# A change to a kernel

A Trainium2 kernel in raw Bass. Each change is traced through the code before it is run; then its result is given, and at the end why.

## The inputs

The reference program's inputs, by name, type and shape:

~~~text
L0_attn_hidden_states: float32 [4, 1024, 256]
L0_attn_cons_vec: float32 [16]
L0_attn_Wq: float32 [256, 256]
L0_attn_bq: float32 [256]
L0_attn_Wk: float32 [256, 256]
L0_attn_bk: float32 [256]
L0_attn_Wv: float32 [256, 256]
L0_attn_bv: float32 [256]
L0_attn_cg_W: float32 [256, 16]
L0_attn_cg_b: float32 [16]
L0_attn_am_W: float32 [16, 16]
L0_attn_am_b: float32 [16]
L0_attn_ca_Win: float32 [256, 768]
L0_attn_ca_bin: float32 [768]
L0_attn_ca_Wout: float32 [256, 256]
L0_attn_ca_bout: float32 [256]
L0_attn_mc_Win: float32 [256, 768]
L0_attn_mc_bin: float32 [768]
L0_attn_mc_Wout: float32 [256, 256]
L0_attn_mc_bout: float32 [256]
L0_attn_Wo: float32 [256, 256]
L0_attn_bo: float32 [256]
L0_ffn_router_w: float32 [256, 8]
L0_ffn_router_b: float32 [8]
L0_ffn_we_gate: float32 [8, 256, 256]
L0_ffn_we_up: float32 [8, 256, 256]
L0_ffn_we_down: float32 [8, 256, 256]
L1_attn_Wq: float32 [256, 256]
L1_attn_Wk: float32 [256, 256]
L1_attn_Wv: float32 [256, 256]
L1_attn_Wo: float32 [256, 256]
L1_attn_alpha_raw: float32 [1, 16, 1, 1]
L1_attn_beta_raw: float32 [1, 16, 1, 1]
L1_ffn_gate_w: float32 [16, 256]
L1_ffn_Wg: float32 [16, 1024, 256]
L1_ffn_Wu: float32 [16, 1024, 256]
L1_ffn_Wd: float32 [16, 256, 1024]
L1_ffn_Sg: float32 [512, 256]
L1_ffn_Su: float32 [512, 256]
L1_ffn_Sd: float32 [256, 512]
~~~

## The kernel

This version passes the check below. Parts that the changes do not touch are left out, as marked.

~~~python
import concourse.bass as bass
from concourse import mybir
from contextlib import ExitStack
F32 = mybir.dt.float32
BF16 = mybir.dt.bfloat16
I32 = mybir.dt.int32
ALU = mybir.AluOpType
ACT = mybir.ActivationFunctionType
AX = mybir.AxisListType
P = 128
B, T, D = 4, 1024, 256
N = B * T
# ... lines 13 to 16 left out
H16, HD16 = 16, 16
# ... lines 18 to 21 left out
CAUSAL_W = 0.7
# ... lines 23 to 29 left out
        self.sem, self.names, self.n, self.at = sem, list(names), len(names), 0
        self.index = {x: k for k, x in enumerate(self.names)}
    def start(self, eng):
        eng.sem_inc(self.sem, self.n)
    def value(self, i, name, back=0):
        return (i + (1 - back)) * self.n + (self.index[name] + 1)
    def wait(self, eng, i, name, back=0, alone=False):
        eng.wait_ge(self.sem, self.value(i, name, back))
        if alone:
            apart(eng, self.passed)
    def done(self, ins, name):
        self.turn(name)
        return ins.then_inc(self.sem, 1)
# ... lines 43 to 47 left out
        self.at = (self.at + 1) % self.n
class Count:
    def __init__(self, sem):
        self.sem, self.base = sem, 0
    def wait(self, eng, value):
        eng.wait_ge(self.sem, self.base + value)
    def up(self, ins, by=1):
        return ins.then_inc(self.sem, by)
    def start(self, eng, by):
        eng.sem_inc(self.sem, by)
class Moves:
    def __init__(self, sem, n=1, credit=1):
        self.sem, self.n, self.credit = sem, n, credit
    def start(self, eng):
        eng.sem_inc(self.sem, 16 * self.n)
    def wait(self, eng, i, back=0):
        eng.wait_ge(self.sem, (i + (1 + self.credit - back)) * (16 * self.n))
    def done(self, dma):
        return dma.then_inc(self.sem, 16)
class Stage:
    def __init__(self, nc, ctx, name, scr):
        self.nc, self.ctx, self.name = nc, ctx, name
        self.passed, self.lent, self.sems = scr["passed"], scr["lent"], []
    def sb(self, name, shape, dt=F32):
        return self.ctx.enter_context(self.nc.sbuf_tensor(f"{self.name}_{name}", shape, dt))
    def ps(self, name, shape, dt=F32):
        return self.ctx.enter_context(self.nc.psum_tensor(f"{self.name}_{name}", shape, dt))
    def kept(self, name):
        return self.nc.alloc_semaphore(f"{self.name}_{name}")
    def sem(self, name):
        sem = self.lent["free"].pop(0) if self.lent["free"] else self.kept(name)
        self.sems.append(sem)
        return sem
    def steps(self, name, names):
        return Steps(self.sem(name), names, self.passed)
# ... lines 83 to 108 left out
def fill_identity(nc, pool, ident, made, before=0):
# ... lines 110 to 114 left out
    last = full
    for c, part in enumerate(parts):
        steps.done(nc.vector.tensor_copy(part, last), (*job, "part", c))
# ... lines 118 to 129 left out
def project_hidden(nc, io, scr):
    with ExitStack() as ctx:
        st = Stage(nc, ctx, "proj", scr)
        T_KINDS = ("mod", "q", "k", "q2", "k2")
        PARTS = {"q": 3, "k": 3}
# ... lines 135 to 145 left out
        part = {x: st.sb(x + "_part", [P, KD, n, CH], BF16) for x, n in PARTS.items()}
        rest = st.sb("rest", [P, CH])
        v1, v2 = st.sb("v1", [P, TT, H16, 32]), st.sb("v2", [P, TT, D])
        BANKS = 7
        bank = [st.ps(f"bank{i}", [P, CH]) for i in range(BANKS)]
# ... lines 151 to 154 left out
        dve_names = []
# ... lines 156 to 158 left out
        mm = st.steps("mm", jobs)
        act_s = st.steps("act", [x for x in jobs if x[1] in on_act])
        dve_s = st.steps("dve", dve_names)
        emptied = lambda job: act_s if job[1] in on_act else dve_s
        loaded = [st.moves(f"loaded{j}", credit=0, kept=True) for j in range(2)]
        stored = {x: st.moves(f"stored_{x}", n) for x, n in {"q": KD, "k": KD, "v": 2}.items()}
        stored |= {(x, j): st.moves(f"stored_{x}{j}") for x in WHOLE for j in range(2)}
        s_w, s_modps, s_modb = st.sem("weights"), st.sem("modps"), st.sem("modb")
# ... lines 167 to 283 left out
def quad_attention(nc, scr, name, parts_q, parts_k, v, out):
# ... lines 285 to 291 left out
    with ExitStack() as ctx:
        st = Stage(nc, ctx, name, scr)
        SLOTS, NPROBS, RING = 3, 4, 3
# ... lines 295 to 297 left out
        ident = st.sb("ident", [P, P], BF16)
        probs = [[st.sb(f"probs{s}{i}", [P, 2, CH]) for i in range(2)] for s in range(NPROBS)]
# ... lines 300 to 304 left out
        sums, rec = st.sb("sums", [P, 16]), st.sb("rec", [P, 16])
# ... lines 306 to 310 left out
        s_made, s_set = st.sem("made"), st.sem("set")
# ... lines 312 to 382 left out
                    last = nc.tensor.matmul(ring[bank_of["turn", h]][:, t * P:(t + 1) * P], shift[h % 2][:, t, :], ident[:], start=True, stop=True)
# ... lines 384 to 537 left out
def pair_attention(nc, scr, name, q, k, v, out):
    PAIRS, KT, HALF = B * 2, T // P, 2
# ... lines 540 to 544 left out
    with ExitStack() as ctx:
        st = Stage(nc, ctx, name, scr)
        SLOTS = 3
# ... lines 548 to 550 left out
        ident = st.sb("ident", [P, P], BF16)
        ones, ones16 = st.sb("ones", [P, 64]), st.sb("ones16", [P, P], BF16)
        NPROBS = 4
        probs = [st.sb(f"probs{s}", [P, 2, CH]) for s in range(NPROBS)]
# ... lines 555 to 559 left out
        got, sums, inv = st.sb("got", [P, CH]), st.sb("sums", [P, CH]), st.sb("inv", [P, CH])
# ... lines 561 to 566 left out
        s_made, s_set = st.sem("made"), st.sem("set")
# ... lines 568 to 770 left out
def mix_and_project(nc, io, scr):
    with ExitStack() as ctx:
        st = Stage(nc, ctx, "mix", scr)
# ... lines 774 to 783 left out
        BANKS = 8
        bank = [st.ps(f"bank{i}", [P, CH]) for i in range(BANKS)]
        kinds = [(x, m) for x in ("mix", "q", "k") for m in range(KD)] + [("v", t) for t in range(TT)]
        jobs = [(j, *x) for j in range(2) for x in kinds]
        dve_names = []
        for j, kind, m in jobs:
            dve_names += [(j, kind, m)] * (kind in ("mix", "v"))
        mm = st.steps("mm", jobs)
        act_s = st.steps("act", [x for x in jobs if x[1] != "v"])
        dve_s = st.steps("dve", dve_names)
        emptied = lambda job: dve_s if job[1] == "v" else act_s
        loaded = [st.moves(f"loaded{j}", 2, credit=0, kept=True) for j in range(2)]
        stored = {"v": st.moves("stored_v"), "mix": st.moves("stored_mix", 1)}
        stored |= {(x, j): st.moves(f"stored_{x}{j}") for x in WHOLE for j in range(2)}
        s_w, s_b = st.sem("weights"), st.sem("bias")
# ... lines 799 to 890 left out
def norm_names(j, tiles=TT):
    return [(j, "stats", t) for t in range(tiles)] + [(j, "aggr", t) for t in range(tiles)] + [(j, "eps"), (j, "inverse")]\
        + [(j, "normed", t) for t in range(tiles)]
def norm_start(nc, dve, dve_s, i, j, y, stats, mv, var, tiles=TT, summed=True):
# ... lines 895 to 903 left out
def norm_end(nc, dve, dve_s, act_s, i, j, y, mv, std, inv, out, tiles=TT):
# ... lines 905 to 910 left out
def meta_output(nc, io, scr):
    with ExitStack() as ctx:
        st = Stage(nc, ctx, "close", scr)
        w = {x: st.sb("w_" + x, [P, KD, D]) for x in ("mix", "out")}
        b_mix, b_scaled, b_out = st.sb("b_mix", [P, KD]), st.sb("b_scaled", [P, KD]), st.sb("b_out", [P, D])
        ident, wr = st.sb("ident", [P, P]), st.sb("wr", [P, KD, NE8])
# ... lines 917 to 923 left out
        new, newT = st.sb("new", [P, TT, D]), [st.sb(f"newT{j}", [P, KD, CH]) for j in range(2)]
        stats, mv = st.sb("stats", [P, TT, 6]), st.sb("mv", [P, TT, 2])
        var, std, inv = st.sb("var", [P, TT]), st.sb("std", [P, TT]), st.sb("inv", [P, TT])
        BANKS = 8
        bank = [st.ps(f"bank{i}", [P, CH]) for i in range(BANKS)]
        kinds = [("mix", m) for m in range(KD)] + [("router", 0)] + [("out", t) for t in range(TT)] + [("turn", m) for m in range(KD)]
        jobs = [(j, *x_) for j in range(2) for x_ in kinds]
        mm = st.steps("mm", jobs)
        act_names, dve_names = [], []
# ... lines 933 to 935 left out
        act_s, dve_s = st.steps("act", act_names), st.steps("dve", dve_names)
        pool_s = st.steps("pool", [(j, t) for j in range(2) for t in range(TT)])
        taken = lambda job: (dve_s, (job[0], "summed", job[2])) if job[1] == "out" else (act_s, job)
        loaded = [st.moves(f"loaded{j}", 3, credit=0, kept=True) for j in range(2)]
        stored = st.moves("stored")
        s_w, s_b, s_made, s_last = st.sem("weights"), st.sem("bias"), st.sem("made"), st.sem("last_router")
# ... lines 942 to 1064 left out
def routed_experts(nc, io, scr):
    E, W = NE8, 2 * D
    NONE = 3e38
    G8 = 8
    with ExitStack() as ctx:
        st = Stage(nc, ctx, "top2", scr)
        wgu, wd = st.sb("wgu", [P, KD, E, W]), st.sb("wd", [P, KD, E, D])
        br, ident = st.sb("br", [P, E]), st.sb("ident", [P, P])
        full = lambda n, dt=F32: st.sb(n, [P, NT32, E], dt)
        each = lambda n, dt=F32: st.sb(n, [P, 2, NT32], dt)
# ... lines 1075 to 1080 left out
        cnt, tiles, begin = (st.sb(n, [P, E]) for n in ("cnt", "tiles", "begin"))
# ... lines 1082 to 1087 left out
        row, spare = st.sb("row", [P, 1]), st.sb("spare", [P, NTILES])
# ... lines 1089 to 1104 left out
        xps, ups, yps = ([st.ps(f"{n}{k}", [P, CH]) for k in range(2)] for n in ("xps", "ups", "yps"))
        hps = st.ps("hps", [P, CH])
        s_in, s_w, s_made, c_ = st.sem("in"), st.sem("weights"), st.sem("made"), st.sem("chain")
# ... lines 1108 to 1126 left out
        def _(pool):
            G = nc.gpsimd
# ... lines 1129 to 1341 left out
def add_routed(nc, io, scr):
    with ExitStack() as ctx:
        st = Stage(nc, ctx, "blend", scr)
        ident, shares = st.sb("ident", [P, P]), st.sb("shares", [P, 2, NT32])
        x, ya, yb = ([st.sb(f"{n}{j}", [P, TT, D]) for j in range(2)] for n in ("x", "ya", "yb"))
        part, y = st.sb("part", [P, TT, D]), st.sb("y", [P, TT, D])
        new, newT = st.sb("new", [P, TT, D]), st.sb("newT", [P, KD, CH])
        stats, mv = st.sb("stats", [P, TT, 6]), st.sb("mv", [P, TT, 2])
        var, std, inv = st.sb("var", [P, TT]), st.sb("std", [P, TT]), st.sb("inv", [P, TT])
        bank = [[st.ps(f"bank{j}{m}", [P, CH]) for m in range(KD)] for j in range(2)]
        jobs = [(j, "turn", m) for j in range(2) for m in range(KD)]
        dve_names, act_names = [], []
# ... lines 1354 to 1356 left out
        mm, act_s, dve_s = st.steps("mm", jobs), st.steps("act", act_names), st.steps("dve", dve_names)
        loaded = [st.moves(f"loaded{j}", 3) for j in range(2)]
        stored, storedT = st.moves("stored"), st.moves("storedT")
        s_in, s_made = st.sem("in"), st.sem("made")
# ... lines 1361 to 1389 left out
        def _(act):
# ... lines 1391 to 1393 left out
            with act.Fori(0, NCH // 2) as i:
                for j in range(2):
# ... lines 1396 to 1400 left out
                    for m in range(KD):
                        mm.wait(act, i, (j, "turn", m))
                        act_s.done(nc.scalar.activation(newT[:, m, :], bank[j][m][:], ACT.Copy), (j, "turn", m))
                    act_s.wait(act, i, (j, "turn", KD - 1))
# ... lines 1405 to 1408 left out
        def _(dve):
# ... lines 1410 to 1412 left out
            with dve.Fori(0, NCH // 2) as i:
                for j in range(2):
# ... lines 1415 to 1418 left out
                    for t in range(TT):
                        dve_s.wait(dve, i, (j, "first", t))
                        dve_s.done(V.scalar_tensor_tensor(y[:, t, :], yb[j][:, t, :], share(1, t), part[:, t, :], ALU.mult, ALU.add), (j, "summed", t))
                    norm_start(nc, dve, dve_s, i, j, y, stats, mv, var)
                    stored.wait(dve, 2 * i + j, back=1)
                    mm.wait(dve, i, (1 - j, "turn", KD - 1), back=1 - j)
                    norm_end(nc, dve, dve_s, act_s, i, j, y, mv, std, inv, new)
HH = 2
HP = H16 // HH
C64 = 64
NC64 = T // C64
SUB = 16
GROUP = P * SUB
GB = GROUP // T
def every_16th(a):
    return a.rearrange("p (s x) -> p x s", x=SUB)
def memory_projections(nc, io, scr):
    with ExitStack() as ctx:
        st = Stage(nc, ctx, "mproj", scr)
        wq, wkv = st.sb("wq", [P, KD, D]), st.sb("wkv", [P, KD, 2 * D])
        ident = st.sb("ident", [P, P])
# ... lines 1440 to 1446 left out
        S = st.sb("S", [P, HH, SUB, HP * HD16])
# ... lines 1448 to 1450 left out
        bank = [st.ps(f"bank{i}", [P, CH]) for i in range(8)]
# ... lines 1452 to 1458 left out
        mm = st.steps("mm", jobs)
# ... lines 1460 to 1468 left out
        dve_names = []
# ... lines 1470 to 1476 left out
        act_s, dve_s = st.steps("act", act_names), st.steps("dve", dve_names)
        pool_s = st.steps("pool", [("far", n) for n in range(len(far))] + [(x, i) for i in range(SUB - 1, 0, -1) for x in ("share", "rows")])
        PARTS = ((0, 0, HP), (1, 0, HP // 2), (1, HP // 2, HP))
        loaded = st.moves("loaded", credit=0, kept=True)
        stored = {x: st.moves("stored_" + x, HH if x in ("v", "s") else 1) for x in ("q", "v", "kT", "s")}
        s_w, s_made, s_alpha = st.sem("weights"), st.sem("made"), st.sem("alpha")
# ... lines 1483 to 1486 left out
        def _(sp):
# ... lines 1488 to 1490 left out
            with sp.Fori(0, N // GROUP) as g:
# ... lines 1492 to 1498 left out
                act_s.wait(sp, g, ("kT", HH - 1, QUADS - 1))
# ... lines 1500 to 1601 left out
        def _(dve):
# ... lines 1603 to 1608 left out
            with dve.Fori(0, N // GROUP) as g:
                for c in range(QUADS):
# ... lines 1611 to 1614 left out
                    act_s.wait(dve, g, ("sqrt", c))
# ... lines 1616 to 1619 left out
                    if c == 0:
                        mm.wait(dve, g, ("kT", HH - 1, QUADS - 1), back=1)
# ... lines 1622 to 1630 left out
                for n, (f, e) in enumerate(zip(far, near)):
# ... lines 1632 to 1635 left out
                    pool_s.wait(dve, g, ("far", n))
# ... lines 1637 to 1646 left out
                for i in range(SUB - 1, 0, -1):
                    for part in range(2):
                        if i + 1 < SUB:
                            dve_s.wait(dve, g, ("rows", i + 1, part))
                        dve_s.done(share(nc.vector, own[part], i, PARTS[part]), ("share", i, part))
                    for part in range(2):
                        dve_s.wait(dve, g, ("share", i, part))
                        dve_s.done(add(nc.vector, own[part], i, PARTS[part]), ("rows", i, part))
def fill_blocks(nc, pool, blocks, made, before):
    G = nc.gpsimd
    G.memset(blocks, 1.0).then_inc(made, 1)
    pool.wait_ge(made, before + 1)
    G.affine_select(out=blocks, in_=blocks, compare_op=ALU.is_ge, fill=0.0, base=0, pattern=[[-HD16, HP]], channel_multiplier=1).then_inc(made, 1)
    pool.wait_ge(made, before + 2)
    G.affine_select(out=blocks, in_=blocks, compare_op=ALU.is_ge, fill=0.0, base=HD16 - 1, pattern=[[HD16, HP]], channel_multiplier=-1).then_inc(made, 1)
def memory_steps(nc, io, scr):
    SPC = C64 // SUB
    W = 32
    with ExitStack() as ctx:
        st = Stage(nc, ctx, "steps", scr)
        two = lambda n, s: [st.sb(f"{n}{j}", s) for j in range(2)]
        kT = two("kT", [P, HH, B, C64])
        v, s_ = two("v", [P, SPC, D]), two("s", [P, SPC, D])
        raw, gates = st.sb("raw", [P, HH]), st.sb("gates", [P, HH])
        beta, beta_row = st.sb("beta", [P, H16]), st.sb("beta_row", [P, D])
# ... lines 1672 to 1693 stand in the diff
        block = st.block()
        @block.sync
        def _(sp):
            load_all(sp, [(raw[:], column(io["m_alpha16"])), (beta[:], io["m_beta"].partition_broadcast(P))], s_w)
# ... lines 1698 to 1703 stand in the diff
                    for to, src in ((v, "v4"), (s_, "s4")):
                        loaded[j].done(sp.dma_start(to[j][W * b:W * b + SUB], scr[src][toks, :].rearrange("(s r) n -> r s n", r=SUB)))
                for half in range(HH):
                    loaded[j].done(sp.dma_start(kT[j][:, half], scr["kT"][half * P:(half + 1) * P, :]
                                                .rearrange("p (b t) -> p b t", b=B)[:, :, bass.ds(c * C64, C64)]))
            with sp.Fori(0, NC64 // 2) as i:
                for j in range(2):
# ... lines 1711 to 1719 stand in the diff
        def _(pool):
            fill_blocks(nc, pool, blocks[:], s_made, 0)
            pool.wait_ge(s_gate, 3)
            nc.gpsimd.tensor_scalar(beta_row[:].rearrange("p (h d) -> p h d", d=HD16), beta[:].unsqueeze(2).broadcast_to([P, H16, HD16]),
                                    2.0, None, ALU.mult).then_inc(s_gate, 1)
            pool.wait_ge(s_gate, 4)
            pool_s.start(pool)
            with pool.Fori(0, NC64 // 2) as i:
# ... lines 1728 to 1731 left out
        def _(act):
            act.wait_ge(s_w, 32)
            nc.scalar.activation(gates[:], raw[:], ACT.Sigmoid).then_inc(s_gate, 1)
            nc.scalar.activation(beta[:], beta[:], ACT.Sigmoid).then_inc(s_gate, 1)
            act.wait_ge(s_gate, 3)
            act_s.start(act)
            with act.Fori(0, NC64 // 2) as i:
                for j in range(2):
                    loaded[j].wait(act, i)
# ... lines 1741 to 1758 stand in the diff
                    if u == 0:
                        act_s.wait(pe, i, f"kT{j}")
                    dve_s.wait(pe, i, (jb, ub, "N", 0), back)
                    mm.done(from_memories(i, j, u, 0), (j, u, "Y", 0))
                    dve_s.wait(pe, i, (jb, ub, "U", 1), back)
                    mm.done(to_memories(jb, ub, 1), (j, u, "N", 1))
                    dve_s.wait(pe, i, (j, u, "U", 0))
                    mm.done(to_memories(j, u, 0), (j, u, "N", 0))
                    dve_s.wait(pe, i, (j, u, "N", 1))
                    mm.done(from_memories(i, j, u, 1), (j, u, "Y", 1))
        @block.vector
        def _(dve):
            V = nc.vector
            for a in (*v, *s_, *U, *Nb):
                last = V.memset(a[:], 0.0)
            last.then_inc(s_zero, 1)
            dve.wait_ge(s_gate, 1)
            V.tensor_scalar(gates[:], gates[:], -0.5, None, ALU.mult).then_inc(s_gate, 1)
            dve.wait_ge(s_made, 3)
            V.tensor_copy(mask[:], blocks[:].unsqueeze(2).broadcast_to([P, HP, HD16])).then_inc(s_made, 1)
            dve.wait_ge(s_made, 4)
            dve.wait_ge(s_zero, 1)
            dve_s.start(dve)
            masks = mask[:].rearrange("p h d -> p (h d)").unsqueeze(1).broadcast_to([P, B, HP * HD16])
            def make_U(i, j, u, half):
                mm.wait(dve, i, (j, u, "Y", half))
                for b in range(B):
# ... lines 1786 to 1809 stand in the diff
    MEM_W = 0.1
    SCALE = float(HD16) ** -0.5
    NEG = -3e38
    PAIRS = H16 // 2
    with ExitStack() as ctx:
        st = Stage(nc, ctx, "chunk", scr)
# ... lines 1816 to 1831 stand in the diff
        mx, sums, rec = (two(n, [P, H16]) for n in ("mx", "sums", "rec"))
        probsT = two("probsT", [P, PAIRS, P])
        ctxT = two("ctxT", [P, HH, P])
        y, new = st.sb("y", [P, J, D]), st.sb("new", [P, J, D])
        newT = each("newT", [P, KD, P])
        stats, mv = st.sb("stats", [P, J, 6]), st.sb("mv", [P, J, 2])
        var, std, inv = st.sb("var", [P, J]), st.sb("std", [P, J]), st.sb("inv", [P, J])
        scores = st.ps("scores", [P, H16, C64])
        turned = st.ps("turned", [P, PAIRS, P])
        ctxps = [st.ps(f"ctx{h}", [P, P]) for h in range(HH)]
        shared = st.ps("out_and_new_turned", [P, D + KD * P])
        outps, newps = shared[:, 0:D], shared[:, D:].rearrange("p (k n) -> p k n", k=KD)
        memps = st.ps("mem_turned", [P, 2, HH, P])
        def order(first, later):
            names = []
            for j in range(J + 1):
                names += [(j, x) for x in first] * (j < J) + [(j - 1, x) for x in later] * (j > 0)
            return names
        alone = lambda x: [(j, x) for j in range(J)]
        pe_order = order(["scores", "mem"], []) + order(["turn"], ["ctx", "out"]) + alone("newT")
        act_order = order(["mem"], ["probs"]) + order(["probsT"], ["ctxT"]) + [(0, "sqrt")] + alone("newT")
# ... lines 1853 to 1859 stand in the diff
        s_w, s_made, s_zero = st.sem("weights"), st.sem("made"), st.sem("zero")
        block = st.block()
        @block.sync
        def _(sp):
            load_all(sp, [(wo[:], rows(io["m_WoT"]))], s_w)
            sp.wait_ge(s_zero, 1)
            for s in loaded:
                s.start(sp)
            with sp.Fori(0, B) as b:
                with sp.Fori(0, T // P // J) as ii:
                    i = b * (T // P // J) + ii
                    for j in range(J):
                        toks = bass.ds((J * i + j) * P, P)
                        dve_s.wait(sp, i, (0, "summed", j), back=1)
# ... lines 1874 to 1881 stand in the diff
                                              scr["v4"][bass.ds((J * i + j) * P + c * C64, C64), :]
                                              .rearrange("t (r a d) -> a t r d", a=2, d=HD16)[a]))
                        assert len(moves) == NL
                        for dst, src in moves:
                            loaded[j].done(sp.dma_start(dst, src))
        @block.gpsimd
        def _(pool):
            fill_identity(nc, pool, ident[:], s_made)
            G = nc.gpsimd
            fill_blocks(nc, pool, blocks[:], s_made, 2)
            G.memset(causal[:], 0.0).then_inc(s_made, 1)
            for c in range(2):
                pool.wait_ge(s_made, 6 + c)
# ... lines 1895 to 1902 stand in the diff
                    loaded[j].wait(pool, i)
                    mm.wait(pool, i, ((j - 2) % J, "scores"), back=(j < 2))
                    for c in range(2):
                        for h in range(HH):
# ... lines 1907 to 1922 stand in the diff
                    o, back = (j - 1) % J, j == 0
                    if step == "scores":
                        pool_s.wait(pe, i, (j, "kexp"))
                        dve_s.wait(pe, i, (o, "s1"), back)
                        for c in range(2):
                            for h in range(HH):
                                last = nc.tensor.matmul(scores[c * C64:(c + 1) * C64, h * HP:(h + 1) * HP, :].rearrange("p h k -> p (h k)"),
# ... lines 1930 to 1940 stand in the diff
                        for r in range(PAIRS):
                            last = nc.tensor.transpose(turned[:, r, :], normed[j][:, 2 * r:2 * r + 2, :].rearrange("p a k -> p (a k)"), ident[:])
                    if step == "ctx":
                        act_s.wait(pe, i, (o, "ctxT") if j else (j, "probsT"))
                        for c in range(2):
                            toks = slice(c * C64, (c + 1) * C64)
                            for h in range(HH):
                                nc.tensor.matmul(ctxps[h][:, toks], mturn[j][:, c, h, :], qT[j][:, h, toks], start=True, stop=False)
                                for r in range(PAIRS // HH):
                                    last = nc.tensor.matmul(ctxps[h][32 * r:32 * r + 32, toks], val[j][c][:, h * (PAIRS // HH) + r, :],
                                                            probsT[j][:, h * (PAIRS // HH) + r, toks], start=False, stop=True)
                    if step == "out":
                        act_s.wait(pe, i, (j, "ctxT"))
                        if j:
                            dve_s.wait(pe, i, (0, "summed", o))
                        else:
                            act_s.wait(pe, i, (J - 1, "newT"), back=1)
                        for kd in range(KD):
                            last = nc.tensor.matmul(outps, ctxT[j][:, kd, :], wo[:, kd, :], start=(kd == 0), stop=(kd == KD - 1))
                    if step == "newT":
                        dve_s.wait(pe, i, (0, "normed", j))
                        if j:
                            act_s.wait(pe, i, (o, "newT"))
                        for m in range(KD):
                            last = nc.tensor.transpose(newps[:, m, :], new[:, j, m * P:(m + 1) * P], ident[:])
                    mm.done(last, (j, step))
        @block.scalar
        def _(act):
            act_s.start(act)
            stored.start(act)
            storedT.start(act)
            with act.Fori(0, N // P // J) as i:
# ... lines 1973 to 1979 stand in the diff
                    if step == "probsT":
                        mm.wait(act, i, (j, "turn"))
                        ins = nc.scalar.activation(probsT[j][:], turned[:], ACT.Copy)
                    if step == "ctxT":
                        mm.wait(act, i, (j, "ctx"))
                        for h in range(HH):
                            ins = nc.scalar.activation(ctxT[j][:, h, :], ctxps[h][:], ACT.Copy)
                    if step == "sqrt":
                        dve_s.wait(act, i, (0, "eps"))
                        ins = nc.scalar.activation(std[:], var[:], ACT.Sqrt)
                    if step == "newT":
                        mm.wait(act, i, (j, "newT"))
                        storedT.wait(act, i, back=1)
                        ins = nc.scalar.activation(newT[j][:], newps, ACT.Copy)
                    act_s.done(ins, (j, step))
                    if step == "newT":
                        act_s.wait(act, i, (j, "newT"))
                        toks = bass.ds((J * i + j) * P, P)
                        storedT.done(act.dma_start(rows(scr["x3T"])[:, :, toks], newT[j][:]))
                stored.done(act.dma_start(scr["x3"][bass.ts(i, J * P), :].rearrange("(t p) n -> p t n", p=P), new[:]))
            stored.wait(act, N // P // J - 1)
            storedT.wait(act, N // P // J - 1)
        @block.vector
        def _(dve):
            V = nc.vector
            for j in range(J):
# ... lines 2006 to 2012 stand in the diff
                for j, step in order(first, later):
                    o2, back2 = (j - 2) % J, j < 2
                    if step == "s1":
                        mm.wait(dve, i, (j, "scores"))
                        ins = V.tensor_tensor(s1[j][:], scores[:], causal[:].unsqueeze(1).broadcast_to([P, H16, C64]), ALU.add)
                    if step == "mx":
                        dve_s.wait(dve, i, (j, "s1"))
                        ins = V.tensor_reduce(mx[j][:], s1[j][:], AX.X, ALU.max)
                    if step == "s2":
                        dve_s.wait(dve, i, (j, "mx"))
                        act_s.wait(dve, i, (o2, "probs"), back2)
                        ins = V.tensor_tensor(s2[j][:], s1[j][:], heads(mx[j]), ALU.subtract)
                    if step == "sums":
                        act_s.wait(dve, i, (j, "probs"))
                        ins = V.tensor_reduce(sums[j][:], probs[j][:], AX.X, ALU.add)
                    if step == "rec":
                        dve_s.wait(dve, i, (j, "sums"))
                        ins = V.reciprocal(rec[j][:], sums[j][:])
                    if step == "normed":
                        dve_s.wait(dve, i, (j, "rec"))
                        mm.wait(dve, i, (j, "turn"), back=1)
                        ins = V.tensor_tensor(normed[j][:], probs[j][:], heads(rec[j]), ALU.mult)
# ... lines 2035 to 2041 left out
                mm.wait(dve, i, (J - 1, "newT"), back=1)
# ... lines 2043 to 2049 left out
def shared_expert_and_choice(nc, io, scr):
    F = NT * NE
    VALS = 5
    FT = FS // P
# ... lines 2054 to 2057 left out
    with ExitStack() as ctx:
        st = Stage(nc, ctx, "choose", scr)
# ... lines 2060 to 2071 left out
        part = [full(f"part{c}", BF16) for c in range(3)]
# ... lines 2073 to 2086 left out
        two = lambda n, s: [st.sb(f"{n}{j}", s) for j in range(2)]
        gel, up, h, down = two("gelu", [P, CH]), two("up", [P, CH]), st.sb("h", [P, FT, CH]), two("down", [P, D])
        bank = {k: [st.ps(f"{k}{j}", [P, CH]) for j in range(2)] for k in ("g", "u", "d")}
        mm, act_s = st.steps("mm_shared", JOBS), st.steps("act_shared", JOBS)
        pool_s = st.steps("pool_shared", [("h", f) for f in range(FT)] + [("y", t) for t in range(TT)])
        loaded, stored = st.moves("loaded_x"), st.moves("stored_y")
        s_w, s_xT, s_router = st.sem("weights"), st.sem("loaded_xT"), st.sem("router")
        two_before = lambda kind, m, n: ((kind, (m - 2) % n), m < 2)
        c_ = st.sem("chain")
        s_st, s_made, s_mm, s_ex = st.sem("stored"), st.sem("made"), st.sem("mm"), st.sem("ex")
# ... lines 2097 to 2118 left out
        def _(pool):
            G = nc.gpsimd
# ... lines 2121 to 2158 left out
        def _(pe):
# ... lines 2160 to 2203 left out
            for t in range(NT):
                shared(NCH - 1, JOBS[t // 2:t // 2 + 1] if t % 2 == 0 else [])
                pe.wait_ge(s_hot, t + 1)
                for e in range(NE):
                    last = nc.tensor.matmul(slots[:, e, :], hot[t % 2][:, e, :], B_[:, t, e, :], start=(t == 0 and e == 0), stop=(t == NT - 1),
                                            skip_group_check=True)
# ... lines 2210 to 2297 left out
def chosen_experts(nc, io, scr):
    FT = FE // P
    with ExitStack() as ctx:
        st = Stage(nc, ctx, "expert", scr)
# ... lines 2302 to 2304 left out
        ident = st.sb("ident", [P, P])
# ... lines 2306 to 2312 left out
        bank = [st.ps(f"bank{i}", [P, CAP]) for i in range(8)]
# ... lines 2314 to 2321 left out
        mm = st.steps("mm", jobs)
        act_s = st.steps("act", [x for x in jobs if x[1] in ("g", "turn")])
        dve_s = st.steps("dve", [x for x in jobs if x[1] in ("u", "d")])
# ... lines 2325 to 2330 left out
        s_in, s_made = st.sem("in"), st.sem("made")
# ... lines 2332 to 2347 left out
        def _(pool):
            G = nc.gpsimd
# ... lines 2350 to 2441 left out
        st = Stage(nc, ctx, "final", scr)
# ... lines 2443 to 2446 left out
        dve_s = st.steps("dve", [x for j in range(2) for x in norm_names(j)])
        act_s = st.steps("act", [(j, "sqrt") for j in range(2)])
        loaded = [st.moves(f"loaded{j}") for j in range(2)]
        stored = [st.moves(f"stored{j}") for j in range(2)]
# ... lines 2451 to 2482 left out
def build(nc, io):
    def d(name, shape, dt=F32):
        return nc.dram_tensor("scratch_" + name, shape, dt, kind="Internal").ap()
    by_head, by_feature, by_token = (B * D, T), (D, N), (N, D)
    scr = {n + "_part": d(n + "_part", (c, *by_head), BF16) for n, c in (("q", 3), ("k", 3))}
    scr |= {n: d(n, by_head) for n in ("q2", "k2", "q3", "k3", "ctx1", "ctx2", "ctx3", "mixed")}
    scr |= {"v1": d("v1", (N, H16 * 32))}
    scr |= {"y2": d("y2", (2 * N + NTILES * P, D)), "shares": d("shares", (P, 2, NT32))}
# ... lines 2491 to 2497 stand in the diff
    passed = ctx.enter_context(nc.semaphore("passed"))
    scr |= {"passed": passed, "lent": {"free": [], "resting": []}}
    scr["logits"] = ctx.enter_context(nc.sbuf_tensor("router_logits", [P, NT32 + TT, NE8], F32))
    project_hidden(nc, io, scr)
# ... lines 2502 to 2542 left out
~~~

## The check

Each version is built for the chip and then run in the instruction-level simulator with its race detector on. The run must end, and the outputs must be finite and agree with the reference within bounds. A version can fail by a data race, a semaphore race, a deadlock, NaN or inf, wrong values, a read of memory that it has not written, or a refusal by the build. The simulator fills memory that was never written with NaN and refuses most reads of bytes that still belong to an earlier tile. The race detector takes semaphore waits and drains, with what follows from them, as order. Queue order serves between TensorE's matmuls and transposes, except in the row-tile case below; on another engine it does not order a compute instruction's write after an earlier compute instruction's read, whatever the distance. It also counts as data races, when nothing orders them, two engines on one PSUM bank and 32-partition quadrant, reads included; two matmuls from different row tiles of one tiling mode into one bank and quadrant; and two Pool instructions in which different Q7 cores both read or both write the same 16 partitions, the cores being counted from each operand's start partition. A wait on an engine's compute instruction covers its earlier compute instructions. Most reads of SBUF or PSUM bytes last written under another tensor's name are refused, padding included.

## Change 1, to the kernel above

~~~diff
--- before.py
+++ after.py
@@ -1672,22 +1672,20 @@
         blocks = st.sb("blocks", [P, HP])
         mask = st.sb("mask", [P, HP, HD16])
         Nb = two("N", [P, B, HP * HD16])
-        masked = two("masked", [P, B, HP * HD16])
         U = two("U", [P, B, HP * HD16])
-        snap = two("snap", [P, B, HH, HD16])
+        snap = two("snap", [P, HH, B, HP * HD16])
         yps = [st.ps(f"yps{j}", [P, HP * HD16]) for j in range(HH)]
         nps = [st.ps(f"nps{j}", [P, B, HP * HD16]) for j in range(HH)]
-        s_w, s_made, s_gate, s_zero = st.sem("raw"), st.sem("made"), st.sem("gates"), st.sem("zeroed")
+        s_w, s_made, s_gate, s_zero, s_clear = (st.sem(n) for n in ("raw", "made", "gates", "zeroed", "memories_cleared"))
         steps = [(j, u) for j in range(2) for u in range(SPC)]
         before = lambda j, u: (steps[steps.index((j, u)) - 1], (j, u) == (0, 0))
         mm = st.steps("mm", [(*s, x, h) for s in steps for x, h in (("Y", 0), ("N", 1), ("N", 0), ("Y", 1))])
         dve_names = []
         for s in steps:
-            dve_names += [(*s, "U", 0), (*s, "masked", 1), (*s, "N", 1)] + [("snap", s[0])] * (s[1] == 0)
-            dve_names += [(*s, "masked", 0), (*s, "N", 0), (*s, "U", 1)]
+            dve_names += [(*s, "U", 0), (*s, "N", 1), (*s, "N", 0), (*s, "U", 1)]
         dve_s = st.steps("dve", dve_names)
         pool_s = st.steps("pool", ["v0", "v1"])
-        act_s = st.steps("act", ["kT0", "kT1"])
+        act_s = st.steps("act", [x for j in range(2) for x in (f"kT{j}", ("snap", j, 0), ("snap", j, 1))])
         ROWS, KEYS = 2 * B, HH
         loaded = [st.moves(f"loaded{j}", ROWS + KEYS) for j in range(2)]
         stored = [st.moves(f"stored{j}") for j in range(2)]
@@ -1698,6 +1696,7 @@
             for s in (*stored, *loaded):
                 s.start(sp)
             sp.wait_ge(s_zero, 1)
+            sp.wait_ge(s_clear, 1)
             def load(c, j):
                 for b in range(B):
                     toks = bass.ds(c * C64 + b * T, C64)
@@ -1711,9 +1710,9 @@
                     mm.wait(sp, i, (1 - j, 0, "N", 1), back=1 - j)
                     load(2 * i + j, j)
                 for j in range(2):
-                    dve_s.wait(sp, i, ("snap", j))
+                    act_s.wait(sp, i, ("snap", j, 1), alone=True)
                     stored[j].done(sp.dma_start(scr["M"][bass.ds(2 * i + j, 1)].rearrange("c p n -> (c p) n"),
-                                                snap[j][:].rearrange("p b h d -> p (b h d)")))
+                                                snap[j][:].rearrange("p h b n -> p (h b n)")))
             for s in stored:
                 s.wait(sp, NC64 // 2 - 1)
         @block.gpsimd
@@ -1741,18 +1740,26 @@
                     for half in range(HH):
                         last = nc.scalar.mul(kT[j][:, half], kT[j][:, half], gates[:, half:half + 1])
                     act_s.done(last, f"kT{j}")
+                    stored[j].wait(act, i, back=1)
+                    dve_s.wait(act, i, (1 - j, SPC - 1, "N", 0), back=1 - j)
+                    act_s.done(nc.scalar.activation(snap[j][:, 0], Nb[0][:], ACT.Copy), ("snap", j, 0))
+                    dve_s.wait(act, i, (j, 0, "N", 1))
+                    act_s.done(nc.scalar.activation(snap[j][:, 1], Nb[1][:], ACT.Copy), ("snap", j, 1))
         @block.tensor
         def _(pe):
-            mm.start(pe)
             pe.wait_ge(s_zero, 1)
             def from_memories(i, j, u, half):
                 for b in range(B):
                     last = nc.tensor.matmul(yps[half][W * b:W * b + SUB, :], kT[j][:, half, b, u * SUB:(u + 1) * SUB], Nb[half][:, b, :],
                                             start=True, stop=True)
                 return last
-            def to_memories(j, u, half):
+            def to_memories(j, u, half, start=False):
                 return nc.tensor.matmul(nps[half][:].rearrange("p b n -> p (b n)"), s_[j][:, u, half * P:(half + 1) * P],
-                                        U[half][:].rearrange("p b n -> p (b n)"), start=True, stop=True)
+                                        U[half][:].rearrange("p b n -> p (b n)"), start=start, stop=True, skip_group_check=True)
+            for half in range(HH):
+                last = to_memories(0, 0, half, start=True)
+            last.then_inc(s_clear, 1)
+            mm.start(pe)
             with pe.Fori(0, NC64 // 2) as i:
                 for j, u in steps:
                     (jb, ub), back = before(j, u)
@@ -1786,24 +1793,18 @@
                     r = slice(W * b, W * b + SUB)
                     last = V.tensor_tensor(U[half][r, b, :], yps[half][r, :], v[j][r, u, half * P:(half + 1) * P], ALU.add)
                 dve_s.done(last, (j, u, "U", half))
-            def add_to_memories(i, j, u, half):
+            def own_blocks(i, j, u, half):
                 mm.wait(dve, i, (j, u, "N", half))
-                dve_s.done(V.tensor_tensor(masked[half][:], nps[half][:], masks, ALU.mult), (j, u, "masked", half))
-                dve_s.wait(dve, i, (j, u, "masked", half))
-                dve_s.done(V.tensor_tensor(Nb[half][:], Nb[half][:], masked[half][:], ALU.add), (j, u, "N", half))
+                if u == half:
+                    act_s.wait(dve, i, ("snap", j, half))
+                dve_s.done(V.tensor_tensor(Nb[half][:], nps[half][:], masks, ALU.mult), (j, u, "N", half))
             with dve.Fori(0, NC64 // 2) as i:
                 for j, u in steps:
                     if u == 0:
                         pool_s.wait(dve, i, f"v{j}")
                     make_U(i, j, u, 0)
-                    add_to_memories(i, j, u, 1)
-                    if u == 0:
-                        dve_s.wait(dve, i, (j, u, "N", 1))
-                        stored[j].wait(dve, i, back=1)
-                        for half in range(HH):
-                            last = V.tensor_reduce(snap[j][:, :, half, :], Nb[half][:].rearrange("p b (h d) -> p b d h", d=HD16), AX.X, ALU.add)
-                        dve_s.done(last, ("snap", j))
-                    add_to_memories(i, j, u, 0)
+                    own_blocks(i, j, u, 1)
+                    own_blocks(i, j, u, 0)
                     make_U(i, j, u, 1)
 def chunk_attention(nc, io, scr):
     J = 4
@@ -1816,16 +1817,14 @@
         wo = st.sb("wo", [P, KD, D])
         ident = st.sb("ident", [P, P])
         blocks = st.sb("blocks", [P, HP])
-        blocksm = st.sb("blocksm", [P, HP])
         causal = st.sb("causal", [P, C64])
         two = lambda n, s: [st.sb(f"{n}{j}", s) for j in range(2)] * (J // 2)
         each = lambda n, s: [st.sb(f"{n}{j}", s) for j in range(J)]
         qT, kT = each("qT", [P, HH, P]), each("kT", [P, HH, P])
-        mem = each("mem", [P, 2, HH, HD16])
+        mem = each("mem", [P, 2, HH, P])
         val = [[st.sb(f"val{j}{c}", [P, PAIRS, 32]) for c in range(2)] for j in range(J)]
         x = each("x", [P, D])
         kexp = two("kexp", [P, 2, HH, HP, C64])
-        mexp = two("mexp", [P, 2, HH, HP, HD16])
         mturn = each("mturn", [P, 2, HH, P])
         s1, s2, probs = (two(n, [P, H16, C64]) for n in ("s1", "s2", "probs"))
         normed = each("pnorm", [P, H16, C64])
@@ -1853,7 +1852,7 @@
         first, later = ("s1", "mx", "s2"), ("sums", "rec", "normed")
         mm, act_s = st.steps("mm", pe_order), st.steps("act", act_order)
         dve_s = st.steps("dve", order(first, later) + [(0, "summed", j) for j in range(J)] + norm_names(0, J))
-        pool_s = st.steps("pool", order(["kexp", "mexp"], []))
+        pool_s = st.steps("pool", order(["kexp"], []))
         NL = 5 + 4
         loaded = [st.moves(f"loaded{j}", NL, credit=1) for j in range(J)]
         stored, storedT = st.moves("stored"), st.moves("storedT", J)
@@ -1874,8 +1873,8 @@
                         moves = [(qT[j][:], rows(scr["q4T"])[:, :, toks]), (kT[j][:], rows(scr["kT"])[:, :, toks]), (x[j][:], scr["x2"][toks, :])]
                         for c in range(2):
                             moves.append((mem[j][:, c], scr["M"].rearrange("c p n -> (c p) n")
-                                          [bass.ds((2 * J * ii + (2 * j + c)) * P, P), bass.ds(b * (HH * HD16), HH * HD16)]
-                                          .rearrange("p (h d) -> p h d", h=HH)))
+                                          [bass.ds((2 * J * ii + (2 * j + c)) * P, P), :]
+                                          .rearrange("p (h n) -> p h n", h=HH)[:, :, bass.ds(b * P, P)]))
                         for c in range(2):
                             for a in range(2):
                                 moves.append((val[j][c][a * C64:(a + 1) * C64, :, a * HD16:(a + 1) * HD16],
@@ -1895,8 +1894,6 @@
                 half = causal[c * C64:(c + 1) * C64, :]
                 G.affine_select(out=half, in_=half, compare_op=ALU.is_ge, fill=NEG, base=0, pattern=[[-1, C64]], channel_multiplier=1).then_inc(s_made, 1)
             pool.wait_ge(s_made, 8)
-            G.tensor_scalar(blocksm[:], blocks[:], MEM_W, None, ALU.mult).then_inc(s_made, 1)
-            pool.wait_ge(s_made, 9)
             pool_s.start(pool)
             with pool.Fori(0, N // P // J) as i:
                 for j in range(J):
@@ -1907,16 +1904,10 @@
                             ins = G.tensor_tensor(kexp[j][:, c, h], kT[j][:, h, c * C64:(c + 1) * C64].unsqueeze(1).broadcast_to([P, HP, C64]),
                                                   blocks[:].unsqueeze(2).broadcast_to([P, HP, C64]), ALU.mult)
                     pool_s.done(ins, (j, "kexp"))
-                    mm.wait(pool, i, ((j - 2) % J, "mem"), back=(j < 2))
-                    for c in range(2):
-                        for h in range(HH):
-                            ins = G.tensor_tensor(mexp[j][:, c, h], mem[j][:, c, h, :].unsqueeze(1).broadcast_to([P, HP, HD16]),
-                                                  blocksm[:].unsqueeze(2).broadcast_to([P, HP, HD16]), ALU.mult)
-                    pool_s.done(ins, (j, "mexp"))
         @block.tensor
         def _(pe):
             pe.wait_ge(s_w, 16)
-            pe.wait_ge(s_made, 9)
+            pe.wait_ge(s_made, 8)
             mm.start(pe)
             with pe.Fori(0, N // P // J) as i:
                 for j, step in pe_order:
@@ -1930,11 +1921,10 @@
                                                         qT[j][:, h, c * C64:(c + 1) * C64], kexp[j][:, c, h].rearrange("p h k -> p (h k)"),
                                                         start=True, stop=True)
                     if step == "mem":
-                        pool_s.wait(pe, i, (j, "mexp"))
                         act_s.wait(pe, i, (o, "mem"), back)
                         for c in range(2):
                             for h in range(HH):
-                                last = nc.tensor.transpose(memps[:, c, h, :], mexp[j][:, c, h].rearrange("p h d -> p (h d)"), ident[:])
+                                last = nc.tensor.transpose(memps[:, c, h, :], mem[j][:, c, h, :], ident[:])
                     if step == "turn":
                         dve_s.wait(pe, i, (j, "normed"))
                         act_s.wait(pe, i, (o, "probsT"), back)
@@ -1973,7 +1963,7 @@
                 for j, step in act_order:
                     if step == "mem":
                         mm.wait(act, i, (j, "mem"))
-                        ins = nc.scalar.activation(mturn[j][:], memps[:], ACT.Copy)
+                        ins = nc.scalar.activation(mturn[j][:], memps[:], ACT.Copy, scale=MEM_W)
                     if step == "probs":
                         dve_s.wait(act, i, (j, "s2"))
                         ins = nc.scalar.activation(probs[j][:], s2[j][:], ACT.Exp, scale=SCALE)
@@ -2006,7 +1996,7 @@
                 for c in range(2):
                     ins = V.memset(val[j][c][:], 0.0)
             ins.then_inc(s_zero, 1)
-            dve.wait_ge(s_made, 9)
+            dve.wait_ge(s_made, 8)
             dve_s.start(dve)
             heads = lambda a: a[:].unsqueeze(2).broadcast_to([P, H16, C64])
             with dve.Fori(0, N // P // J) as i:
@@ -2491,7 +2481,7 @@
     scr |= {n: d(n, by_feature) for n in ("x2T", "x3T", "q4T")}
     scr |= {n: d(n, by_token) for n in ("x1", "x2", "x3", "v2", "v3", "v4", "s4", "acc")}
     scr |= {n: d(n, by_feature) for n in ("kT",)}
-    scr |= {"M": d("M", (NC64, P, B * HH * HD16))}
+    scr |= {"M": d("M", (NC64, P, HH * B * P))}
     scr |= {"turned": d("turned", (4 * CH,)), "sums": d("sums", (4 * CH,))}
     scr |= {"idx": d("idx", (P, NE, CT), I32), "wts": d("wts", (P, NE, CT))}
     ctx = ExitStack()
~~~

### Trace

1. Hunks in order.
 - memory_steps, declarations: `masked` goes. `snap` becomes `[P, HH, B, HP * HD16]`. A semaphore `s_clear` is added. `dve_names` becomes U0, N1, N0, U1 per step. `act_s` gains two snap names per j.
 - SP prologue: a wait on `s_clear`.
 - SP store: waits `("snap", j, 1)` on `act_s` with `alone=True`; the source is the wide snap.
 - ACT: two copies of `Nb` into `snap` per j.
 - PE: `to_memories` defaults to start=False; two start=True matmuls run first; `mm.start` moves after them.
 - DVE: `own_blocks` writes `nps * masks` straight to `Nb`; the reduce is gone.
 - chunk_attention: `blocksm` and `mexp` go; `mem` is `[P, 2, HH, P]`; the M load is re-indexed; `s_made` thresholds go 9 to 8; the PE transposes `mem`; ACT scales by `MEM_W`.
 - build: M is `(NC64, P, HH * B * P)`.

2. PSUM accumulation. Each `nps[half]` is 4*128 = 512 fp32, one full bank. Does every start=False matmul find its bits set and a known base? The preliminary `to_memories(0, 0, half, start=True)` covers 128 partitions and 512 columns. It multiplies `s_[0]` by `U[half]`, both zeroed by `V.memset(a[:], 0.0)`, behind `pe.wait_ge(s_zero, 1)`. The result is 0 with all bits set. The Trainium skill's PSUM page says that only TensorE instructions change the bits, so VectorE reads leave them alone, and that, among plain matmuls, only a start in the same bank and quadrant clears them. The starts in this stage go to `yps`, and a 2 KiB `nps` tile that fits one bank leaves no room in it for `yps`. The sums persist. `skip_group_check=True` is passed for the reopened group.

3. Values. Before, Nb gained mask*delta at each step; now Nb = mask*(sum of deltas), which is the same quantity. First trip, (0,0,"N",1): `to_memories(1, 3, 1)` uses zero U[1] and zero `s_[1]`, adding 0. Unmasked cross-head sums over 16 chunks of 4 steps stay finite, so the zero mask makes no NaN.

4. Can the first DMA overwrite `s_[0]` under the preliminary matmul? `load(0, 0)` is behind `sp.wait_ge(s_clear, 1)`, incremented by the second matmul itself. Matmuls complete in order, so both are covered. `s_[1]` is loaded after mm (0,0,"N",1), the last reader of its zeros. U[0] is first written after mm (0,0,"Y",0), which is later on the PE than the preliminary matmuls.

5. PE against DVE on `nps`. N1 of a step waits on DVE (jb,ub,"U",1), which follows that step's N1 and N0 reads. N0 waits on (j,u,"U",0), after the previous N0 read. DVE reads only after `mm.wait(... "N", half)`. Neither bank is shared in time. For yps, Y0 waits on the previous N0 and Y1 on the current N1; both follow the earlier U read of that bank.

6. `Nb` hazards. DVE writes Nb[1] after mm N1, which follows the previous Y1, the PE reader. It writes Nb[0] after mm N0, following Y0. DVE write after DVE write is tied through the PE: Y0 waits for DVE N0, Y1 waits for DVE N1, and the next mm wait comes later. The multiply has one PSUM input and one SBUF input, with an fp32 SBUF output, which is legal.

7. ACT snapshots against DVE. For j=0, trip i, snap(0,0) waits (1,3,"N",0) of trip i-1. At i=0 that is a value no greater than n, met by `dve_s.start(dve)`, which stands after `dve.wait_ge(s_zero, 1)`; the zeroed Nb is ordered. For j=1 it waits (0,3,"N",0) of the same trip. The next writer of Nb[0] is (j,0,"N",0); with u == half == 0 it waits for snap(j,0). snap(j,1) waits (j,0,"N",1), and the next writer of Nb[1] is (j,1,"N",1), where u == half == 1 puts the wait. Both halves show the state at chunk start, as the old reduce did.

8. snap reuse and store. ACT waits `stored[j]` with back=1: (0+1)*16 = 16 at i=0 from the start; 80 at i=4, meaning stores 0..3; 128 at i=7. Store i is issued only after snap(j,1) of trip i, so one DMA per semaphore is in flight. SP's wait on snap(j,1) covers snap(j,0), an earlier ACT instruction. The final wait, (7+2)*16 = 144, matches 16 + 8*16. What `apart` does under `alone=True` is in left-out lines; only its call is printed.

9. Is there a cycle? Trip i: SP loads j=0, and loads j=1 after mm (0,0,"N",1). That matmul needs kT0, issued by ACT before any snap wait. ACT then waits for DVE (0,0,"N",1), which has no snap wait of its own. DVE N0 waits snap(0,0), already possible. PE (1,0,"Y",0) needs kT1, which ACT issues after snap(0,1), itself met. SP's snap(1,1) wait needs (1,0,"N",1) and nothing later on DVE. The next load of j=0 needs mm (1,0,"N",1). The chain moves forward with no loop. In the middle and last trips the shape is the same.

10. Order checks in `turn`: ACT issues kT0, snap00, snap01, kT1, snap10, snap11, as listed. DVE issues U0, N1, N0, U1, as listed. PE's preliminary matmuls bypass `mm.done`. The Pool loop body, lines 1728 to 1731, is left out and unchanged.

11. Shapes through DRAM. snap flattens to 2*4*128 = 1024 columns; M has 1024. The load takes rows of chunk 8*ii + 2*j + c, at most 8+6+1 = 15 of 16, splits 1024 as h=2, n=512, and slices b*128..+128, giving [128, 2, 128] for `mem[j][:, c]`. Column order within b is (head, d), what `mexp` produced. Two runtime offsets were present before as well; now the second is taken after the rearrange.

12. The removed PE wait on `mexp`: who orders the load of `mem[j]` before the transpose? `pe_order` has (j,"scores") just before (j,"mem"). scores waits `pool_s` (j,"kexp"), and Pool had done `loaded[j].wait(pool, i)` for all NL = 9 moves (3+2+4). Covered. Reload: SP waits the previous (0,"summed",j). The body of summed is left out; it consumes the out step, which the PE runs after all mem steps.

13. Pool and thresholds. kexp[j] reuse still waits on scores of j-2, two buffers. `s_made`: 2 from identity, 3 from blocks, 1 memset, 2 selects = 8. PE, DVE and Pool wait 8. `blocksm` has no printed reader left.

14. ACT `Copy, scale=MEM_W`: the Trainium skill's ScalarE page gives func(scale*in+bias), so mturn = 0.1*N transposed, as before. `memps` guards are the unchanged act and mm "mem" waits. Writing mturn in the next trip waits for mm mem, after the previous ctx. The transpose is fp32 128x128 into fp32 PSUM, legal.

15. Space: steps grows by 7 KiB and loses 4; chunk grows by 7 KiB and loses about 4, its listed tiles being near 118 KiB. No concern arises.

16. Weighing. No fault is found. The riskiest new access is ACT's read of Nb[1] against the next DVE overwrite, closed by `if u == half: act_s.wait(dve, i, ("snap", j, half))`. Next is the persistent PSUM sum, closed by the start=True pair and `s_clear`. Residual doubt lies in the unseen `apart` and the handling of the reopened group. The forecast is a pass.

Verdict before the run: it passes the check (chance of passing: 87 in 100).

### Result

The version passed the check.

## Why change 1 passed

A near version failed with a data race:

~~~text
PsumBankConflict: PSUM bank conflict (core 0): PE WRITE(steps_nps0) and the earlier PE WRITE(steps_nps0) both use PSUM bank 2, partitions 0-31, and nothing orders them: the earlier instruction is PE instruction #6919 and engine PE is only synchronized with PE instructions through #6918. PSUM collision: two Tensor Engine matmuls from different row tiles (stationary operands at SBUF partitions 0 and 32, tiling mode 32x128) write the same PSUM bank quadrant (partitions 0-127 and 0-127) without ordering. The PE array runs different row tiles of one tiling mode concurrently; on trn2 this is NRT error 1004 (PSUM_COLLISION) at 4 or more fp32 columns per matmul and silently wrong sums at 1-2 columns [cut]
~~~

From that version to this one (the hunks that bear on the fault; 12 others are left out):

~~~diff
--- before.py
+++ after.py
@@ -1672,21 +1671,20 @@
         beta, beta_row = st.sb("beta", [P, H16]), st.sb("beta_row", [P, D])
         blocks = st.sb("blocks", [P, HP])
-        mask, part = st.sb("mask", [P, HP, HD16]), st.sb("part", [P, HP, HD16])
+        mask = st.sb("mask", [P, HP, HD16])
         Nb = two("N", [P, B, HP * HD16])
-        U = two("U", [P, HP * HD16])
+        U = two("U", [P, B, HP * HD16])
         snap = two("snap", [P, HH, B, HP * HD16])
         yps = [st.ps(f"yps{j}", [P, HP * HD16]) for j in range(HH)]
         nps = [st.ps(f"nps{j}", [P, B, HP * HD16]) for j in range(HH)]
-        mps = [st.ps(f"mps{j}", [P, B, HP * HD16]) for j in range(HH)]
-        s_w, s_made, s_gate, s_zero = st.sem("raw"), st.sem("made"), st.sem("gates"), st.sem("zeroed")
+        s_w, s_made, s_gate, s_zero, s_clear = (st.sem(n) for n in ("raw", "made", "gates", "zeroed", "memories_cleared"))
         steps = [(j, u) for j in range(2) for u in range(SPC)]
         before = lambda j, u: (steps[steps.index((j, u)) - 1], (j, u) == (0, 0))
-        mm = st.steps("mm", [(*s, x, h) for s in steps for x, h in (("Y", 0), ("N", 1), ("M", 1), ("N", 0), ("Y", 1), ("M", 0))])
+        mm = st.steps("mm", [(*s, x, h) for s in steps for x, h in (("Y", 0), ("N", 1), ("N", 0), ("Y", 1))])
         dve_names = []
         for s in steps:
-            dve_names += [(*s, "U", 0), (*s, "N", 1), (*s, "N", 0), (*s, "U", 1)] + [("snap", s[0])] * (s[1] == 0)
+            dve_names += [(*s, "U", 0), (*s, "N", 1), (*s, "N", 0), (*s, "U", 1)]
         dve_s = st.steps("dve", dve_names)
         pool_s = st.steps("pool", ["v0", "v1"])
-        act_s = st.steps("act", ["kT0", "kT1"])
+        act_s = st.steps("act", [x for j in range(2) for x in (f"kT{j}", ("snap", j, 0), ("snap", j, 1))])
         ROWS, KEYS = 2 * B, HH
         loaded = [st.moves(f"loaded{j}", ROWS + KEYS) for j in range(2)]
@@ -1752,18 +1755,10 @@
                 return last
             def to_memories(j, u, half, start=False):
-                for b in range(B):
-                    r = slice(W * b, W * b + W)
-                    last = nc.tensor.matmul(nps[half][:, b, :], s_[j][r, u, half * P:(half + 1) * P], U[half][r, :],
-                                            start=start, stop=True, skip_group_check=True)
-                return last
-            def to_turned_memories(j, u, half, start=False):
-                for b in range(B):
-                    r = slice(W * b, W * b + W)
-                    last = nc.tensor.matmul(mps[half][:, b, :], U[half][r, :], s_[j][r, u, half * P:(half + 1) * P],
-                                            start=start, stop=True, skip_group_check=True)
-                return last
+                return nc.tensor.matmul(nps[half][:].rearrange("p b n -> p (b n)"), s_[j][:, u, half * P:(half + 1) * P],
+                                        U[half][:].rearrange("p b n -> p (b n)"), start=start, stop=True, skip_group_check=True)
             for half in range(HH):
-                to_memories(0, 0, half, start=True)
-                to_turned_memories(0, 0, half, start=True)
+                last = to_memories(0, 0, half, start=True)
+            last.then_inc(s_clear, 1)
+            mm.start(pe)
             with pe.Fori(0, NC64 // 2) as i:
                 for j, u in steps:
@@ -1793,15 +1784,19 @@
             dve.wait_ge(s_made, 3)
             V.tensor_copy(mask[:], blocks[:].unsqueeze(2).broadcast_to([P, HP, HD16])).then_inc(s_made, 1)
-            V.tensor_scalar(part[:], blocks[:].unsqueeze(2).broadcast_to([P, HP, HD16]), MEM_W, None, ALU.mult).then_inc(s_made, 1)
-            dve.wait_ge(s_made, 5)
+            dve.wait_ge(s_made, 4)
             dve.wait_ge(s_zero, 1)
             dve_s.start(dve)
-            over = lambda m: m[:].rearrange("p h d -> p (h d)").unsqueeze(1).broadcast_to([P, B, HP * HD16])
+            masks = mask[:].rearrange("p h d -> p (h d)").unsqueeze(1).broadcast_to([P, B, HP * HD16])
             def make_U(i, j, u, half):
                 mm.wait(dve, i, (j, u, "Y", half))
-                dve_s.done(V.tensor_tensor(U[half][:], yps[half][:], v[j][:, u, half * P:(half + 1) * P], ALU.add), (j, u, "U", half))
+                for b in range(B):
+                    r = slice(W * b, W * b + SUB)
+                    last = V.tensor_tensor(U[half][r, b, :], yps[half][r, :], v[j][r, u, half * P:(half + 1) * P], ALU.add)
+                dve_s.done(last, (j, u, "U", half))
             def own_blocks(i, j, u, half):
                 mm.wait(dve, i, (j, u, "N", half))
-                dve_s.done(V.tensor_tensor(Nb[half][:], nps[half][:], over(mask), ALU.mult), (j, u, "N", half))
+                if u == half:
+                    act_s.wait(dve, i, ("snap", j, half))
+                dve_s.done(V.tensor_tensor(Nb[half][:], nps[half][:], masks, ALU.mult), (j, u, "N", half))
             with dve.Fori(0, NC64 // 2) as i:
                 for j, u in steps:
~~~

The easiest break is in the memory update, where all four batches accumulate in one bank: `nps[half]` holds 4 × 128 fp32 columns. The passing code issues one matmul per half, with `s_[j][:, u, half * P:(half + 1) * P]` over all 128 partitions against `U[half][:].rearrange("p b n -> p (b n)")`. Batches stay apart because `make_U` writes only `U[half][r, b, :]`, and `V.memset(a[:], 0.0)` over `*U` leaves the other blocks zero.

The near version looped over b with operands `s_[j][r, u, ...]` and `U[half][r, :]`, where `r = slice(W * b, W * b + W)`. Batches 0 and 1 therefore sit in row tiles 0 and 32 and write different columns of the same bank. The message names `steps_nps0` and exactly those partitions. The rule comes from the message and the Trainium skill's PSUM page: queue order does not separate different row tiles of one tiling mode in one bank and quadrant. At 128 columns both give error 1004 on the chip (not run).

The accumulation added here holds because `to_memories(0, 0, half, start=True)` puts zeros in the bank and sets its bits, and `sp.wait_ge(s_clear, 1)` keeps the first load off its operand. The snapshots hold through `act_s.wait(dve, i, ("snap", j, half))`.

The trace in hindsight. The forecast was right. Steps 2, 4 and 7 decided it: a zeroed bank with its bits set, loads held behind `s_clear`, and each `Nb` half protected until it is copied. The recounts agree: 144 = 16 + 8 × 16, `s_made` 8, NL 9, highest chunk 15. One gap: the trace never asked whether the matmuls into one bank share a row tile, nor said that the zero off-diagonal blocks of `U` make the single full-partition matmul correct. Step 8 left `apart` open, step 12 the "summed" body, and step 2 took `skip_group_check=True` on trust; the pass settles these for the simulator only.

To carry over. When per-batch matmuls accumulate into one PSUM bank, check the start partition of each stationary operand: slices at partitions 0 and 32 are different row tiles, and where the matmuls are of one tiling mode, queue order does not keep their writes to one bank and quadrant apart. If one full-partition matmul replaces them, check that the moving operand is zero outside each batch's block.
